# A change to a kernel

A Trainium2 kernel in raw Bass. Each change is traced through the code before it is run; then its result is given, and at the end why.

## The inputs

From the reference program:

~~~python
kernel_name = 'mk_gnn_resnorm_d1_gnn_r32_a27dbc'
_drawn_inputs = setup_inputs
def setup_inputs(seed: int=0):
    np.random.seed(seed)
    _w = jnp.asarray
    def _rec_inputs():
        import jax
        import jax.numpy as jnp
        _gk = jax.random.key(seed)
        x = -0.000202 + 1 * jax.random.normal(jax.random.fold_in(_gk, 1), (25000, 256), jnp.float32)
        src = jax.random.randint(jax.random.fold_in(_gk, 2), (12500,), 0, 25000, jnp.int32)
        dst = jax.random.randint(jax.random.fold_in(_gk, 3), (12500,), 0, 25000, jnp.int32)
        _o = jnp.argsort(dst, stable=True)
        src = src[_o]
        dst = dst[_o]
        edge_attr_256 = -5.16925e-05 + 1.00005 * jax.random.normal(jax.random.fold_in(_gk, 11), (12500, 256), jnp.float32)
        return (x, src, dst, edge_attr_256)
    x, src, dst, edge_attr_256 = _rec_inputs()
    def _L0_gnn_setup():
        import jax, jax.numpy as jnp
        import numpy as np
        N, E, F = (25000, 12500, 256)
        EPS = 1e-05
        def _bn(h, gamma, beta):
            mu = jnp.mean(h, axis=0)
            var = jnp.var(h, axis=0)
            return (h - mu) * jax.lax.rsqrt(var + EPS) * gamma + beta
        key = jax.random.key(seed)
        ks = jax.random.split(key, 8)
        def w(k, shape):
            return jax.random.normal(k, shape, jnp.float32) * 0.05
        return {'x': jax.random.normal(ks[0], (N, F), jnp.float32), 'edge_index': jax.random.randint(ks[1], (2, E), 0, N, dtype=jnp.int32), 'edge_attr': jax.random.normal(ks[2], (E, F), jnp.float32), 'w_full1': w(ks[3], (F, 3 * F)), 'b_full1': jnp.zeros((F,), jnp.float32), 'w_full2': w(ks[4], (F, F)), 'b_full2': jnp.zeros((F,), jnp.float32), 'w_n1': w(ks[5], (F, 3 * F)), 'b_n1': jnp.zeros((F,), jnp.float32), 'w_n2': w(ks[6], (F, F)), 'b_n2': jnp.zeros((F,), jnp.float32), 'gamma_int': jnp.ones((F,), jnp.float32), 'beta_int': jnp.zeros((F,), jnp.float32), 'gamma_bn': jnp.ones((F,), jnp.float32), 'beta_bn': jnp.zeros((F,), jnp.float32)}
    _L0_gnn_all = _L0_gnn_setup()
    _L0_gnn_in = {k: v for k, v in _L0_gnn_all.items() if k in ('w_full1', 'b_full1', 'w_full2', 'b_full2', 'w_n1', 'b_n1', 'w_n2', 'b_n2', 'gamma_int', 'beta_int', 'gamma_bn', 'beta_bn')}
    del _L0_gnn_all
    return {'x': x, 'src': src, 'dst': dst, 'edge_attr_256': edge_attr_256, 'L0_gnn_w_full1': _L0_gnn_in['w_full1'], 'L0_gnn_b_full1': _L0_gnn_in['b_full1'], 'L0_gnn_w_full2': _L0_gnn_in['w_full2'], 'L0_gnn_b_full2': _L0_gnn_in['b_full2'], 'L0_gnn_w_n1': _L0_gnn_in['w_n1'], 'L0_gnn_b_n1': _L0_gnn_in['b_n1'], 'L0_gnn_w_n2': _L0_gnn_in['w_n2'], 'L0_gnn_b_n2': _L0_gnn_in['b_n2'], 'L0_gnn_gamma_int': _L0_gnn_in['gamma_int'], 'L0_gnn_beta_int': _L0_gnn_in['beta_int'], 'L0_gnn_gamma_bn': _L0_gnn_in['gamma_bn'], 'L0_gnn_beta_bn': _L0_gnn_in['beta_bn']}
def setup_inputs(seed=0):
    import zlib
    import numpy as np
    out = dict(_drawn_inputs(seed))
    spreads = {'L0_gnn_b_full1': (0.0, 0.8),
     'L0_gnn_b_full2': (0.0, 0.8),
     'L0_gnn_b_n1': (0.0, 0.295),
     'L0_gnn_b_n2': (0.0, 0.1),
     'L0_gnn_gamma_int': (1.0, 0.6),
     'L0_gnn_beta_int': (0.0, 0.8),
     'L0_gnn_gamma_bn': (1.0, 0.2),
     'L0_gnn_beta_bn': (0.0, 0.1)}
    factors = {}
    for name, (base, spread) in spreads.items():
        noise = np.random.default_rng([zlib.crc32(name.encode()), seed]).standard_normal(out[name].shape)
        drawn = base * np.exp(spread * noise) if base else spread * noise
        out[name] = jnp.asarray(drawn.astype(out[name].dtype))
    for name, factor in factors.items():
        out[name] = (out[name] * factor).astype(out[name].dtype)
    return out
~~~

## The kernel

This version passes the check below. Parts that the changes do not touch are left out, as marked.

~~~python
from contextlib import ExitStack
import concourse.bass as bass
from concourse import mybir
F32 = mybir.dt.float32
F32R = mybir.dt.float32r
I32 = mybir.dt.int32
ALU = mybir.AluOpType
ACT = mybir.ActivationFunctionType
P = 128
EPS = 1e-5
def in_order(eng, body, pieces, ring):
    for first, count in pieces:
        looped = count // ring * ring if count >= 2 * ring else 0
        if looped:
            with eng.Fori(0, looped // ring) as i:
                for u in range(ring):
                    s = first + u
                    body(i * ring + s, s % ring, i + s // ring)
        for s in range(first + looped, first + count):
            body(s, s % ring, s // ring)
def gnn_program(nc, x, src, dst, edge_attr, w_full1, b_full1, w_full2, b_full2,
                w_n1, b_n1, w_n2, b_n2, gamma_int, beta_int, gamma_bn, beta_bn, out):
    N, F = x.shape
    E = edge_attr.shape[0]
    KC = 3 * F // P
    MC = F // P
    TG = 4
    GE = TG * P
    G = E // GE
# ... lines 30 to 32 left out
    NT = (E + P - 1) // P
# ... lines 34 to 36 left out
    assert ZR * P * (G + 1) == TR
    RJ = 5
    NJ = N // P
    C = NJ // RJ
# ... lines 41 to 47 stand in the diff
    hm_dram = nc.dram_tensor("hm_dram", (G + 1, P, HM), F32, kind="Internal").ap()
    table = nc.dram_tensor("node_table", (TR, F), F32, kind="Internal").ap()
    w1 = [w_full1, w_n1]
    w2 = [w_full2, w_n2]
    b1 = [b_full1, b_n1]
    b2 = [b_full2, b_n2]
    H, M = 0, 1
    ctx = ExitStack()
    def sem(name):
        return ctx.enter_context(nc.semaphore(name))
    def rows_of(g):
        return [P] * TG if not (isinstance(g, int) and g == G) else TAIL
    with ctx:
        def keep(name, shape, dt=F32):
            return ctx.enter_context(nc.sbuf_tensor(name, shape, dt))
        bank = ctx.enter_context(nc.psum_tensor("bank", [P, 8, 512], F32))
        ident = keep("ident", [P, P])
        ones = keep("ones", [P, P])
        dst_col = keep("dst_col", [P, (G + 1) * TG])
        scatter_idx = keep("scatter_idx", [P, (G + 1) * TG], I32)
        earlier = keep("earlier", [P, (G + 1) * TG])
        ones_r = keep("ones_r", [P, P], F32R)
        h_scale, h_shift = keep("h_scale", [P, MC]), keep("h_shift", [P, MC])
        hm_kept = ctx.enter_context(ExitStack())
        hm_res = hm_kept.enter_context(nc.sbuf_tensor("hm_res", [P, RG, HM], F32))
# ... lines 73 to 79 left out
        def hm_of(ring, g, slot, part, rows=slice(0, P)):
# ... lines 81 to 84 left out
        def pass_waits(eng, n):
            eng.sem_inc(passed[n], 1)
# ... lines 87 to 101 left out
        with ExitStack() as s1:
            def sb(name, shape, dt=F32):
                return s1.enter_context(nc.sbuf_tensor(name, shape, dt))
# ... lines 105 to 108 left out
            raw = hm_res[:, RG - 2:RG, :].rearrange("p g n -> p (g n)")
            W1 = 2 * MC * 3 * F
            assert W1 + 2 * MC * F <= 2 * HM
            w1_raw = raw[:, 0:W1].rearrange("p (b c k) -> p b c k", b=2, c=MC)
            w2_raw = raw[:, W1:W1 + 2 * MC * F].rearrange("p (b c k) -> p b c k", b=2, c=MC)
# ... lines 114 to 116 left out
            h_stats = sb("h_stats", [P, MC, (G + 1) * 6])
            h_mv = sb("h_mv", [P, MC, 2])
# ... lines 119 to 121 left out
            gamma_c, beta_c = sb("gamma_c", [P, MC]), sb("beta_c", [P, MC])
            drow = sb("drow", [P, 2, GE], I32)
            before = sb("before", [P, GE])
# ... lines 125 to 128 left out
            idx = sb("idx", [P, 2, (G + 1) * TG], I32)
            cur = sb("cur", [P, 2, 2, TG], I32)
            lane = sb("lane", [P, G + 1, TG], I32)
            lane_f = sb("lane_f", [P, (G + 1) * TG])
# ... lines 133 to 139 stand in the diff
            land_x = [sem("land_x0"), sem("land_x1")]
            land_e = [sem("land_e0"), sem("land_e1")]
            drow_in = [sem("drow_in0"), sem("drow_in1")]
            turned, hi_ready, lo_ready = sem("turned"), sem("hi_ready"), sem("lo_ready")
            l1h_done, l1n_step = sem("l1h_done"), sem("l1n_step")
            silu_done, ghi_ready, glo_ready = sem("silu_done"), sem("ghi_ready"), sem("glo_ready")
            l2_done = [sem("l2h_done"), sem("l2n_done")]
            taken = [sem("h_taken"), sem("m_taken")]
            h_counted = sem("h_counted")
            stored = [sem("hm_stored0"), sem("hm_stored1")]
            counted, zeroed = sem("counted"), sem("zeroed")
            stats_done, bn1, idx_step = sem("stats_done"), sem("bn1"), sem("idx_step")
            bn1_var, bn1_std = sem("bn1_var"), sem("bn1_std")
            lane_made = sem("lane_made")
            bank_of = [[0, 1], [2, 3]]
            TURN, L2 = 4, 6
            units = [(1, b, k) for b in range(2) for k in range(KC)] + \
# ... lines 157 to 161 left out
            def _(sp):
# ... lines 163 to 168 left out
                def load_rows(g, slot):
                    rows = rows_of(g)
                    if len(rows) == TG:
                        sp.dma_start(land[:, slot, 2, :, :],
                                     edge_rows(g, 0, GE).rearrange("(t p) f -> p t f", p=P)).then_inc(land_e[slot], 16)
                        sp.dma_start(drow[:, slot, :], dst[bass.ds(g * GE, GE)].rearrange("(o n) -> o n", o=1)
                                     .to_broadcast([P, GE])).then_inc(drow_in[slot], 16)
                    else:
                        for t, r in enumerate(rows):
                            sp.dma_start(land[0:r, slot, 2, t, :], edge_rows(g, t, r)).then_inc(land_e[slot], 16)
# ... lines 179 to 188 stand in the diff
                sp.dma_start(b2b[:, :], b2[M].rearrange("(o f) -> o f", o=1).to_broadcast([P, F])).then_inc(vec_in, 16)
                load_rows(1, 1)
                sp.wait_ge(c_zero, 1)
                def store(g, slot):
                    sp.wait_ge(taken[H], g * 2 + 2)
                    pass_waits(sp, "sp")
                    sp.wait_ge(taken[M], g * 2 + 2)
                    pass_waits(sp, "sp")
                    sp.dma_start(hm_dram[bass.ds(g, 1), :, :].rearrange("o p n -> (o p) n"),
                                 hm[:, slot, :]).then_inc(stored[slot], 16)
                def body(g, slot, turn):
                    sp.dma_start(table[bass.ds(g * (P * ZR), P * ZR), :].rearrange("(p j) f -> p j f", p=P),
                                 zero[:, :].unsqueeze(1).to_broadcast([P, ZR, F])).then_inc(zeroed, 16)
                    if not is_kept(g - 1):
                        store(g - 1, 1 - slot)
                    if not (isinstance(g, int) and g + 2 > G):
                        sp.wait_ge(turned, KC * g + KC)
                        pass_waits(sp, "sp")
                        sp.wait_ge(counted, g + 1)
                        pass_waits(sp, "sp")
                        load_rows(g + 2, slot)
# ... lines 210 to 214 left out
                for t, r in enumerate(TAIL):
                    at = MC * GE + t * F
# ... lines 217 to 221 left out
            def _(pool):
# ... lines 223 to 248 left out
                pool.iota(lane[:, :, :], pattern=[[0, G + 1], [P, TG]], base=N, channel_multiplier=1).then_inc(lane_made, 1)
                def body(g, slot, turn):
                    if not (isinstance(g, int) and g + 2 > G):
                        pool.wait_ge(turned, KC * g + KC)
                        gather(g + 2, slot)
                in_order(pool, body, [(0, 1), (1, G - 4), (G - 3, 2)], 2)
            @block.scalar
            def _(act):
# ... lines 257 to 264 stand in the diff
                    if not (isinstance(g, int) and g == 0):
                        act.wait_ge(l1n_step, KC * g + (k + 1 - KC))
                    act.activation(xT[0][:, k, 0:n], bank[:, TURN + k % 2, 0:n], ACT.Copy).then_inc(hi_ready, 1)
                def silu(g, b):
# ... lines 269 to 278 left out
                def take_h(g, slot, turn):
                    n = GE if len(rows_of(g)) == TG else REST
                    if not is_kept(g) and not (isinstance(g, int) and g < RG + 2):
                        act.wait_ge(h_counted, g - 1)
                        act.wait_ge(stored[slot], (turn - (RG + 1 - slot) // 2) * 16)
                    for c in range(MC):
                        act.wait_ge(l2_done[H], g * 2 + c + 1)
                        act.activation(hm_of(hm, g, slot, slice(c * GE, c * GE + n)), bank[:, L2 + c, 0:n], ACT.Identity,
                                       bias=b2c[:, c:c + 1]).then_inc(taken[H], 1)
                def body(g, slot, turn):
                    silu(g, H)
# ... lines 290 to 299 stand in the diff
            def _(dve):
                dve.wait_ge(idx_in, 64)
                dve.tensor_copy(idx_f[:, :, :], idx_raw[:, :, :]).then_inc(idx_float, 1)
                dve.wait_ge(idx_turned, 1)
                for i in range(2):
                    dve.tensor_copy(idx[:, i, 0:NT], bank[:, 0, i * P:i * P + NT]).then_inc(idx_ready, 1)
                dve.tensor_copy(dst_col[:, 0:NT], bank[:, 0, 0:NT]).then_inc(idx_ready, 1)
                dve.memset(earlier[:, :], 0.0).then_inc(idx_ready, 1)
# ... lines 308 to 316 stand in the diff
                    dve.tensor_tensor(xT[1][:, k, 0:n], bank[:, TURN + k % 2, 0:n],
                                      xT[0][:, k, 0:n].bitcast(F32), ALU.subtract).then_inc(lo_ready, 1)
                def split(g, b):
                    n = GE if len(rows_of(g)) == TG else REST
# ... lines 321 to 329 left out
                def take_m(g, slot):
                    rows = rows_of(g)
                    if len(rows) == TG:
                        for q in range(2):
                            dve.wait_ge(l2_done[M], g * 2 + q + 1)
                            at = MC * GE + 2 * q * F
# ... lines 336 to 338 left out
                    else:
                        dve.wait_ge(l2_done[M], g * 2 + 1)
                        for t, r in enumerate(rows):
                            at = MC * GE + t * F
# ... lines 343 to 345 left out
                def count_h(g, slot):
                    n = GE if len(rows_of(g)) == TG else REST
                    dve.wait_ge(taken[H], g * 2 + 2)
                    pass_waits(dve, "dve")
                    for c in range(MC):
                        last = dve.bn_stats(h_stats[:, c, bass.ds(g * 6, 6)], hm_of(hm, g, slot, slice(c * GE, c * GE + n)))
                    last.then_inc(h_counted, 1)
                def count_earlier(g, slot, turn):
# ... lines 354 to 357 left out
                    at = 0
# ... lines 359 to 365 left out
                    last.then_inc(counted, 1)
                def body(g, slot, turn):
                    split(g, H)
                    if not (isinstance(g, int) and g == 0):
                        take_m(g - 1, 1 - slot)
                        count_h(g - 1, 1 - slot)
# ... lines 372 to 405 stand in the diff
                pe.wait_ge(c_ident, 2)
# ... lines 407 to 419 stand in the diff
                    n_in = 8 if len(rows) == TG else 2 * len(rows)
                    if k == 0:
                        pe.wait_ge(land_x[slot], turn * 128 + 16 * n_in)
                    if k == 2 * F // P:
                        pe.wait_ge(land_e[slot], turn * 16 + (16 if len(rows) == TG else 32))
                    if not (isinstance(g, int) and g == 0 and k < 2):
                        pe.wait_ge(lo_ready, KC * g + k - 1)
                    kind, half = divmod(k, F // P)
# ... lines 428 to 445 left out
                def layer2_h(g):
# ... lines 447 to 458 left out
                def layer2_m(g):
                    rows = rows_of(g)
                    pe.wait_ge(glo_ready, 4 * g + 4)
                    for t, r in enumerate(rows):
# ... lines 463 to 465 left out
                        for k in range(MC):
                            for v, w in ((0, 0), (0, 1), (1, 0)):
                                last = pe.matmul(bank[0:r, L2 + t // 2, (t % 2) * F:(t % 2 + 1) * F],
                                                 g_hl[v][:, M, k, t * P:t * P + r], w2hl[w][:, M, k, :],
                                                 start=(i == 0), stop=(i == 3 * MC - 1))
                                i += 1
                        if t % 2 == 1:
# ... lines 473 to 488 stand in the diff
        with ExitStack() as s2:
            def sb(name, shape, dt=F32):
                return s2.enter_context(nc.sbuf_tensor(name, shape, dt))
            R2 = 4
# ... lines 493 to 507 left out
            def is_first(g, n=1):
                return isinstance(g, int) and g < n
# ... lines 510 to 542 left out
                def body(g, slot, turn):
                    if not is_kept(g):
                        sp.wait_ge(scored, g + 1)
                        pass_waits(sp, "sp")
                        load_h(g + R2, slot)
                    sp.wait_ge(same_ready, g + 1)
                    pass_waits(sp, "sp")
                    load_dst(g + R2, slot)
                    if not is_kept(g):
                        load_m(g + R2, slot)
# ... lines 553 to 585 left out
                def body(g, slot, turn):
                    low(g, slot)
                    if not (isinstance(g, int) and g == G):
                        message(g + 1, (slot + 1) % R2, turn + (slot + 1) // R2)
                        compare(g + 1, (slot + 1) % R2, turn + (slot + 1) // R2)
# ... lines 591 to 622 left out
                def body(g, slot, turn):
                    if not (isinstance(g, int) and g + 1 > G):
                        high(g + 1, slot + 1)
                    if not (isinstance(g, int) and g + 2 > G):
                        score_of(g + 2, (slot + 2) % R2, turn + (slot + 2) // R2)
                    take_sums(g, slot)
# ... lines 629 to 663 left out
                def body(g, slot, turn):
                    if not (isinstance(g, int) and g + 1 > G):
                        turn_scores(g + 1, 1 - slot)
                    combine(g, slot)
# ... lines 668 to 688 left out
        with ExitStack() as s3:
            def sb(name, shape, dt=F32):
                return s3.enter_context(nc.sbuf_tensor(name, shape, dt))
            R = 3
            RT = 2 * R
# ... lines 694 to 706 stand in the diff
            row_var = sb("row_var", [P, RT, RJ])
            row_rstd = sb("row_rstd", [P, RT, RJ])
            row_shift = sb("row_shift", [P, RT, RJ])
            table_v = table[0:NMAIN, :].rearrange("(p c j) f -> p c (j f)", p=P, c=C)
            x_v = x[0:NMAIN, :].rearrange("(p c j) f -> p c (j f)", p=P, c=C)
            out_v = out[0:NMAIN, :].rearrange("(p c j) f -> p c (j f)", p=P, c=C)
            acc2 = sb("acc2", [P, W])
            shift_hl = sb("shift_hl", [64, 2 * F], F32R)
            gamma_row, beta_row = sb("gamma_row", [P, F]), sb("beta_row", [P, F])
            n_scale, n_shift = sb("n_scale", [P, F]), sb("n_shift", [P, F])
            n_mean, n_var = sb("n_mean", [P, F]), sb("n_var", [P, F])
            def chunk(v, c):
                return v[:, bass.ds(c, 1), :].rearrange("p o n -> p (o n)")
# ... lines 720 to 723 left out
            stays = {}
            def chunks_in_order(eng, body):
                for first, count in PIECES:
                    stays["now"] = first < RES
                    in_order(eng, body, [(first, count)], RT)
            def in_res(c):
                return c < RES if isinstance(c, int) else stays["now"]
# ... lines 731 to 737 stand in the diff
            tail_in, sq_ready, sq_summed = sem("tail_in"), sem("sq_ready"), sem("sq_summed")
# ... lines 739 to 766 stand in the diff
            def sums_dve(dve):
                dve.memset(shift_hl[:, :].bitcast(F32), 0.0)
                dve.memset(acc2[:, :], 0.0).then_inc(sq_zero, 1)
                dve.wait_ge(sq_zero, 1)
                def body(c, slot, turn):
                    dve.wait_ge(sq_ready, c + 1)
# ... lines 773 to 811 stand in the diff
            tail_ready, tail_stored, tail_step, tail_std = sem("tail_ready"), sem("tail_stored"), sem("tail_step"), sem("tail_std")
# ... lines 813 to 819 stand in the diff
                def body(c, slot, turn):
                    if not is_first(c, R):
                        sp.wait_ge(y_ready, c - R + 1)
# ... lines 823 to 835 stand in the diff
                sp.wait_ge(tail_stored, 16)
                for i in range(R):
                    sp.wait_ge(out_done[i], 16 * ((C - i + R - 1) // R))
# ... lines 839 to 859 stand in the diff
            def _(dve):
                sums_dve(dve)
                def scale(c, slot, turn):
                    if not in_res(c):
                        dve.wait_ge(t_again[slot], (turn - RES // RT) * 16 + 16)
                    t = kept(c, slot).rearrange("p (j f) -> p j f", f=F)
                    dve.tensor_tensor(t, t, n_scale[:, :].unsqueeze(1).to_broadcast([P, RJ, F]), ALU.mult).then_inc(t_scaled, 1)
# ... lines 867 to 875 stand in the diff
                        elif between:
                            between[j]()
                def variance_steps(c, slot):
                    mean, var = row_mean[:, slot, :], row_var[:, slot, :]
                    def mean_of():
                        dve.wait_ge(y_ready, c + 1)
                        dve.tensor_scalar(mean, row_sum[:, slot, :], 1.0 / F, None, ALU.mult).then_inc(small, 1)
# ... lines 883 to 894 left out
                def invert(c, slot):
                    dve.wait_ge(std_ready, c + 1)
                    dve.reciprocal(row_rstd[:, slot, :], row_var[:, slot, :]).then_inc(inverse, 1)
                def shift_of(c, slot):
                    dve.wait_ge(inverse, c + 1)
                    dve.scalar_tensor_tensor(out=row_shift[:, slot, :], in0=row_mean[:, slot, :], scalar=-1.0,
                                             in1=row_rstd[:, slot, :], op0=ALU.mult, op1=ALU.mult).then_inc(coef, 1)
                def norm(c, slot, turn):
                    dve.wait_ge(coef, c + 1)
                    if not is_first(c, R):
                        dve.wait_ge(out_done[slot % R], turn * 32 + 16 * (slot // R))
                    pass_waits(dve, "dve")
                    for j in range(NA, RJ):
                        last = dve.tensor_scalar(ob[:, slot % R, row(j)], kept(c, slot, row(j)), row_rstd[:, slot, j:j + 1],
                                                 row_shift[:, slot, j:j + 1], ALU.mult, ALU.add)
                    last.then_inc(normed_dve, 1)
                def body(c, slot, turn):
# ... lines 912 to 915 left out
                        scale(c + 1, (slot + 1) % RT, turn + (slot + 1) // RT)
                    if not is_first(c, 2):
                        shift_of(*two_back)
                    relu_add(c, slot, [] if is_first(c, 1) else variance_steps(c - 1, (slot + RT - 1) % RT))
# ... lines 920 to 941 stand in the diff
                link(dve.tensor_tensor(tt, tt, tail_x[0:n, :], ALU.add))
                link(dve.scalar_tensor_tensor(out=tt, in0=tt, scalar=0.0, in1=tail_x[0:n, :],
                                              op0=ALU.max, op1=ALU.add, accum_out=total))
# ... lines 945 to 948 left out
                link(dve.scalar_tensor_tensor(out=var, in0=squares, scalar=1.0 / F, in1=var, op0=ALU.mult, op1=ALU.subtract))
                dve.tensor_scalar(var, var, 0.0, EPS, ALU.max, ALU.add).then_inc(tail_var, 1)
                dve.wait_ge(tail_std, 1)
# ... lines 952 to 957 stand in the diff
                def squares(c, slot):
                    act.wait_ge(y_ready, c + 1)
                    if not is_first(c, 1):
                        act.wait_ge(y_squared, c)
                    pass_waits(act, "act")
# ... lines 963 to 969 left out
                def norm(c, slot, turn):
                    act.wait_ge(coef, c + 1)
                    if not is_first(c, R):
                        act.wait_ge(out_done[slot % R], turn * 32 + 16 * (slot // R))
                    pass_waits(act, "act")
                    for j in range(NA):
                        last = act.activation(ob[:, slot % R, row(j)], kept(c, slot, row(j)), ACT.Identity,
                                              bias=row_shift[:, slot, j:j + 1], scale=row_rstd[:, slot, j:j + 1])
                    last.then_inc(normed, 1)
                def put(c, slot):
                    act.wait_ge(normed, c + 1)
                    act.wait_ge(normed_dve, c + 1)
                    pass_waits(act, "act")
                    act.dma_start(chunk(out_v, c), ob[:, slot % R, :]).then_inc(out_done[slot % R], 16)
                def body(c, slot, turn):
                    if not is_first(c, 3):
                        put(c - 3, (slot + RT - 3) % RT)
                    if not is_first(c, 2):
                        norm(c - 2, (slot + RT - 2) % RT, turn - (1 if slot < 2 else 0))
# ... lines 989 to 994 stand in the diff
                root(C - 1, (C - 1) % RT)
# ... lines 996 to 1004 stand in the diff
def kernel(**inputs):
    import numpy as np
    import concourse.bacc as bacc
# ... lines 1008 to 1019 left out
~~~

## The check

Each version is built for the chip and then run in the instruction-level simulator with its race detector on. The run must end, and the outputs must be finite and agree with the reference within bounds. A version can fail by a data race, a semaphore race, a deadlock, NaN or inf, wrong values, a read of memory that it has not written, or a refusal by the build. The simulator fills memory that was never written with NaN and refuses most reads of bytes that still belong to an earlier tile. The race detector takes semaphore waits and drains, with what follows from them, as order. Queue order serves between TensorE's matmuls and transposes, except in the row-tile case below; on another engine it does not order a compute instruction's write after an earlier compute instruction's read, whatever the distance. It also counts as data races, when nothing orders them, two engines on one PSUM bank and 32-partition quadrant, reads included; two matmuls from different row tiles of one tiling mode into one bank and quadrant; and two Pool instructions in which different Q7 cores both read or both write the same 16 partitions, the cores being counted from each operand's start partition. A wait on an engine's compute instruction covers its earlier compute instructions. Most reads of SBUF or PSUM bytes last written under another tensor's name are refused, padding included.

## Change 1, to the kernel above

~~~diff
--- before.py
+++ after.py
@@ -41,7 +41,8 @@
     assert C * RJ == NJ
     NTAIL = N - NJ * P
     NMAIN = NJ * P
-    RES = 24
+    RES = 30
+    STREAM = C - RES
     HM = MC * GE + TG * F
     RG = 9
     assert RG % 2 == 1 and RG + 4 < G
@@ -133,7 +134,7 @@
             dup = sb("dup", [P, (G + 1) * TG])
             c_ident, c_ones, c_mask = sem("c_ident"), sem("c_ones"), sem("c_mask")
             c_zero, c_idx = sem("c_zero"), sem("c_idx")
-            idx_in, w_in, vec_in = sem("idx_in"), sem("w_in"), sem("vec_in")
+            idx_in, w1_in, w2_in, vec_in = sem("idx_in"), sem("w1_in"), sem("w2_in"), sem("vec_in")
             idx_float, idx_turned, idx_ready = sem("idx_float"), sem("idx_turned"), sem("idx_ready")
             w_turned, w_hi, w_lo = sem("w_turned"), sem("w_hi"), sem("w_lo")
             cur_ready = sem("cur_ready")
@@ -179,10 +180,12 @@
                         sp.dma_start(drow[:, slot, 0:REST], dst[G * GE:E].rearrange("(o n) -> o n", o=1)
                                      .to_broadcast([P, REST])).then_inc(drow_in[slot], 16)
                 for b in range(2):
-                    sp.dma_start(w1_raw[:, b, :, :], w1[b].rearrange("(c m) k -> m c k", m=P)).then_inc(w_in, 16)
+                    sp.dma_start(w1_raw[:, b, :, :], w1[b].rearrange("(c m) k -> m c k", m=P)).then_inc(w1_in, 16)
+                for b in range(2):
+                    sp.dma_start(w2_raw[:, b, :, :], w2[b].rearrange("(c m) k -> m c k", m=P)).then_inc(w2_in, 16)
+                sp.wait_ge(land_x[0], 16)
                 load_rows(0, 0)
                 for b in range(2):
-                    sp.dma_start(w2_raw[:, b, :, :], w2[b].rearrange("(c m) k -> m c k", m=P)).then_inc(w_in, 16)
                     sp.dma_start(b1c[:, b, :], b1[b].rearrange("(c m) -> m c", m=P), allow_slow_non_contiguous=True).then_inc(vec_in, 16)
                 for to, v in ((b2c, b2[H]), (gamma_c, gamma_int), (beta_c, beta_int)):
                     sp.dma_start(to[:, :], v.rearrange("(c m) -> m c", m=P), allow_slow_non_contiguous=True).then_inc(vec_in, 16)
@@ -257,8 +260,7 @@
                 for u, (layer, b, k) in enumerate(units):
                     act.wait_ge(w_turned, u + 1)
                     to = (w1hl if layer == 1 else w2hl)[0][:, b, k, :]
-                    act.activation(to, bank[:, TURN + u % 2, 0:F], ACT.Copy).then_inc(w_hi, 1)
-                act.wait_ge(vec_in, 16 * 6)
+                    act.activation(to, bank[:, TURN + u % 4, 0:F], ACT.Copy).then_inc(w_hi, 1)
                 def round_chunk(g, k):
                     n = GE if len(rows_of(g)) == TG else REST
                     act.wait_ge(turned, KC * g + k + 1)
@@ -290,10 +292,15 @@
                     if not (isinstance(g, int) and g == G):
                         for k in range(KC):
                             round_chunk(g + 1, k)
-                    silu(g, M)
-                    take_h(g, slot, turn)
+                    if isinstance(g, int) and g == G:
+                        take_h(g, slot, turn)
+                        silu(g, M)
+                    else:
+                        silu(g, M)
+                        take_h(g, slot, turn)
                 for k in range(KC):
                     round_chunk(0, k)
+                act.wait_ge(vec_in, 16 * 6)
                 groups_in_order(act, body, [(0, 1), (1, RG - 1), (RG, 1), (RG + 1, G - 2 - RG), (G - 1, 2)], 2)
                 bn_std(act, h_mv[:, :, 1], bn1_var, bn1_std)
             @block.vector
@@ -308,9 +315,8 @@
                 for u, (layer, b, k) in enumerate(units):
                     dve.wait_ge(w_hi, u + 1)
                     hl = w1hl if layer == 1 else w2hl
-                    dve.tensor_tensor(hl[1][:, b, k, :], bank[:, TURN + u % 2, 0:F],
+                    dve.tensor_tensor(hl[1][:, b, k, :], bank[:, TURN + u % 4, 0:F],
                                       hl[0][:, b, k, :].bitcast(F32), ALU.subtract).then_inc(w_lo, 1)
-                dve.wait_ge(vec_in, 16 * 6)
                 def rest_chunk(g, k):
                     n = GE if len(rows_of(g)) == TG else REST
                     dve.wait_ge(hi_ready, KC * g + k + 1)
@@ -372,34 +378,41 @@
                     if not (isinstance(g, int) and g == G):
                         for k in range(KC):
                             rest_chunk(g + 1, k)
-                    split(g, M)
-                    count_earlier(g, slot, turn)
+                    if isinstance(g, int) and g == G:
+                        count_earlier(g, slot, turn)
+                        count_h(g, slot)
+                        receivers()
+                        dve.wait_ge(h_counted, G + 1)
+                        for c in range(MC):
+                            last = dve.bn_aggr(h_mv[:, c, :], h_stats[:, c, :])
+                        last.then_inc(stats_done, 1)
+                        split(g, M)
+                        dve.wait_ge(stats_done, 1)
+                        bn_coefficients(dve, h_mv[:, :, 0], h_mv[:, :, 1], gamma_c[:, :], beta_c[:, :], h_scale[:, :],
+                                        h_shift[:, :], bn1, bn1_var, bn1_std)
+                        take_m(g, slot)
+                    else:
+                        split(g, M)
+                        count_earlier(g, slot, turn)
+                def receivers():
+                    dve.wait_ge(lane_made, 1)
+                    dve.wait_ge(counted, G + 1)
+                    steps = [
+                        lambda: dve.tensor_copy(lane_f[:, :], lane[:, :, :].rearrange("p g t -> p (g t)")),
+                        lambda: dve.tensor_scalar(dup[:, :], earlier[:, :], 0.0, None, ALU.is_gt),
+                        lambda: dve.tensor_tensor(lane_f[:, 0:NT], lane_f[:, 0:NT], dst_col[:, 0:NT], ALU.subtract),
+                        lambda: dve.tensor_tensor(lane_f[:, 0:NT], lane_f[:, 0:NT], dup[:, 0:NT], ALU.mult),
+                        lambda: dve.tensor_tensor(scatter_idx[:, 0:NT], lane_f[:, 0:NT], dst_col[:, 0:NT], ALU.add),
+                    ]
+                    for i, step in enumerate(steps):
+                        step().then_inc(idx_step, 1)
+                        dve.wait_ge(idx_step, i + 1)
                 for k in range(KC):
                     rest_chunk(0, k)
+                dve.wait_ge(vec_in, 16 * 6)
                 dve.wait_ge(c_mask, 2)
                 dve.wait_ge(idx_ready, 4)
                 groups_in_order(dve, body, [(0, 1), (1, RG - 1), (RG, 1), (RG + 1, G - 2 - RG), (G - 1, 2)], 2)
-                count_h(G, G % 2)
-                take_m(G, G % 2)
-                dve.wait_ge(lane_made, 1)
-                dve.wait_ge(counted, G + 1)
-                steps = [
-                    lambda: dve.tensor_copy(lane_f[:, :], lane[:, :, :].rearrange("p g t -> p (g t)")),
-                    lambda: dve.tensor_scalar(dup[:, :], earlier[:, :], 0.0, None, ALU.is_gt),
-                    lambda: dve.tensor_tensor(lane_f[:, 0:NT], lane_f[:, 0:NT], dst_col[:, 0:NT], ALU.subtract),
-                    lambda: dve.tensor_tensor(lane_f[:, 0:NT], lane_f[:, 0:NT], dup[:, 0:NT], ALU.mult),
-                    lambda: dve.tensor_tensor(scatter_idx[:, 0:NT], lane_f[:, 0:NT], dst_col[:, 0:NT], ALU.add),
-                ]
-                for i, s in enumerate(steps):
-                    s().then_inc(idx_step, 1)
-                    dve.wait_ge(idx_step, i + 1)
-                dve.wait_ge(h_counted, G + 1)
-                for c in range(MC):
-                    last = dve.bn_aggr(h_mv[:, c, :], h_stats[:, c, :])
-                last.then_inc(stats_done, 1)
-                dve.wait_ge(stats_done, 1)
-                bn_coefficients(dve, h_mv[:, :, 0], h_mv[:, :, 1], gamma_c[:, :], beta_c[:, :], h_scale[:, :], h_shift[:, :],
-                                bn1, bn1_var, bn1_std)
             @block.tensor
             def _(pe):
                 pe.wait_ge(idx_float, 1)
@@ -407,13 +420,15 @@
                 for i in range(2):
                     last = pe.transpose(bank[:, 0, i * P:i * P + NT], idx_f[0:NT, i, :], ident[0:NT, 0:NT])
                 last.then_inc(idx_turned, 1)
-                pe.wait_ge(w_in, 64)
+                pe.wait_ge(w1_in, 32)
                 for u, (layer, b, k) in enumerate(units):
-                    if u >= 2:
-                        pe.wait_ge(w_lo, u - 1)
+                    if u == units.index((2, 0, 0)):
+                        pe.wait_ge(w2_in, 32)
+                    if u >= 4:
+                        pe.wait_ge(w_lo, u - 3)
                     for c in range(MC):
                         raw = (w1_raw if layer == 1 else w2_raw)[:, b, c, k * P:(k + 1) * P]
-                        last = pe.transpose(bank[:, TURN + u % 2, c * P:(c + 1) * P], raw, ident[:, :])
+                        last = pe.transpose(bank[:, TURN + u % 4, c * P:(c + 1) * P], raw, ident[:, :])
                     last.then_inc(w_turned, 1)
                 def turn_chunk(g, k, slot, turn):
                     rows = rows_of(g)
@@ -473,16 +488,21 @@
                             last.then_inc(l2_done[M], 1)
                 def body(g, slot, turn):
                     for k in range(KC):
+                        if isinstance(g, int) and g == 0 and k + 2 < KC:
+                            turn_chunk(0, k + 2, 0, 0)
                         layer1(g, H, k)
                     if not (isinstance(g, int) and g == 0):
                         layer2_m(g - 1)
+                    if isinstance(g, int) and g == G:
+                        layer2_h(g)
                     for k in range(KC):
                         layer1(g, M, k)
                         if not (isinstance(g, int) and g == G):
                             turn_chunk(g + 1, k, 1 - slot, turn + slot)
-                    layer2_h(g)
+                    if not (isinstance(g, int) and g == G):
+                        layer2_h(g)
                 pe.wait_ge(w_lo, len(units))
-                for k in range(KC):
+                for k in range(2):
                     turn_chunk(0, k, 0, 0)
                 in_order(pe, body, [(0, 1), (1, G - 2), (G - 1, 2)], 2)
                 layer2_m(G)
@@ -694,13 +714,13 @@
             W = RJ * F
             assert RES % RT == 0
             res = sb("res", [P, RES, W])
-            tr = sb("tr", [P, RT, W])
             xr = sb("xr", [P, R, W])
             ob = sb("ob", [P, R, W])
             unread = sb("unread", [P, W], mybir.dt.bfloat16)
             tail_t = sb("tail_t", [P, F])
             tail_x = sb("tail_x", [P, F])
             tail_o = sb("tail_o", [P, F])
+            tail_v = sb("tail_v", [P, 5])
             row_sum = sb("row_sum", [P, RT, RJ])
             row_sq = sb("row_sq", [P, RT, RJ])
             row_mean = sb("row_mean", [P, RT, RJ])
@@ -731,7 +751,7 @@
             def kept(c, slot, part=slice(0, W)):
                 if in_res(c):
                     return res[:, bass.ds(c, 1), part].rearrange("p o n -> p (o n)")
-                return tr[:, slot % RT, part]
+                return res[:, RES - RT + slot, part]
             def row(j):
                 return slice(j * F, (j + 1) * F)
             t_in = [sem(f"t_in{i}") for i in range(RT)]
@@ -739,28 +759,33 @@
             rows_in, tail_sq, sq_zero = sem("rows_in"), sem("tail_sq"), sem("sq_zero")
             n_step, shift_ready = sem("n_step"), sem("shift_ready")
             cols_ready, bn2, bn2_var, bn2_std = sem("cols_ready"), sem("bn2"), sem("bn2_var"), sem("bn2_std")
+            SQ = 7
+            def chunk_of(s):
+                return s + RES if is_first(s, STREAM) else s - STREAM
+            def summed(s, slot):
+                if is_first(s, STREAM):
+                    return res[:, RES - RT + slot, :]
+                return res[:, bass.ds(s - STREAM, 1), :].rearrange("p o n -> p (o n)")
             def sums_sp(sp):
                 sp.dma_start(tail_t[0:NTAIL, :], table[NMAIN:N, :]).then_inc(tail_in, 16)
                 sp.dma_start(tail_x[0:NTAIL, :], x[NMAIN:N, :]).then_inc(tail_in, 16)
                 for to, v in ((gamma_row, gamma_bn), (beta_row, beta_bn)):
                     sp.dma_start(to[:, :], v.rearrange("(o f) -> o f", o=1).to_broadcast([P, F])).then_inc(rows_in, 16)
-                def body(c, slot, turn):
-                    if not is_first(c, RT):
-                        sp.wait_ge(sq_ready, c - RT + 1)
-                        pass_waits(sp, "sp")
-                    sp.dma_start(kept(c, slot), chunk(table_v, c)).then_inc(t_in[slot], 16)
-                stays["now"] = True
-                in_order(sp, body, [(0, RT), (RT, RES - RT)], RT)
-                stays["now"] = False
-                in_order(sp, body, [(RES, C - RES)], RT)
+                def body(s, slot, turn):
+                    if is_first(s, STREAM) and s >= RT:
+                        sp.wait_ge(sq_ready, s - RT + 1)
+                    sp.dma_start(summed(s, slot), chunk(table_v, chunk_of(s))).then_inc(t_in[slot], 16)
+                in_order(sp, body, [(0, STREAM), (STREAM, RES - RT)], RT)
+                sp.wait_ge(sq_ready, STREAM)
+                in_order(sp, body, [(C - RT, RT)], RT)
             def sums_act(act):
-                def body(c, slot, turn):
+                def body(s, slot, turn):
                     act.wait_ge(t_in[slot], turn * 16 + 16)
-                    if not is_first(c, R):
-                        act.wait_ge(sq_summed, c - R + 1)
+                    if not is_first(s, R):
+                        act.wait_ge(sq_summed, s - R + 1)
                     pass_waits(act, "act")
-                    act.activation(ob[:, slot % R, :], kept(c, slot), ACT.Square).then_inc(sq_ready, 1)
-                chunks_in_order(act, body)
+                    act.activation(ob[:, slot % R, :], summed(s, slot), ACT.Square).then_inc(sq_ready, 1)
+                in_order(act, body, [(0, STREAM), (STREAM, RES)], RT)
                 act.wait_ge(tail_in, 32)
                 act.activation(tail_o[0:NTAIL, :], tail_t[0:NTAIL, :], ACT.Square).then_inc(tail_sq, 1)
                 bn_std(act, n_var[:, :], bn2_var, bn2_std)
@@ -773,39 +798,39 @@
                     if not is_first(c, 1):
                         dve.wait_ge(sq_summed, c)
                     dve.tensor_tensor(acc2[:, :], acc2[:, :], ob[:, slot % R, :], ALU.add).then_inc(sq_summed, 1)
-                chunks_in_order(dve, body)
+                in_order(dve, body, [(0, STREAM), (STREAM, RES)], RT)
                 dve.wait_ge(rows_in, 32)
                 dve.wait_ge(cols_ready, 1)
                 dve.tensor_scalar(n_mean[:, :], bank[:, CS, 0:F], 1.0 / N, None, ALU.mult).then_inc(n_step, 1)
                 dve.wait_ge(n_step, 1)
                 dve.tensor_tensor(n_var[:, :], n_mean[:, :], n_mean[:, :], ALU.mult).then_inc(n_step, 1)
                 dve.wait_ge(n_step, 2)
-                dve.scalar_tensor_tensor(out=n_var[:, :], in0=bank[:, 1, 0:F], scalar=1.0 / N, in1=n_var[:, :],
+                dve.scalar_tensor_tensor(out=n_var[:, :], in0=bank[:, SQ, 0:F], scalar=1.0 / N, in1=n_var[:, :],
                                          op0=ALU.mult, op1=ALU.subtract).then_inc(n_step, 1)
                 dve.wait_ge(n_step, 3)
                 bn_coefficients(dve, n_mean[:, :], n_var[:, :], gamma_row[:, :], beta_row[:, :],
                                 n_scale[:, :], n_shift[:, :], bn2, bn2_var, bn2_std)
-                for half in range(2):
-                    to = slice(half * F, (half + 1) * F)
-                    for r in (0, 32):
-                        last = dve.tensor_copy(shift_hl[r:r + 1, to], n_shift[r:r + 1, :])
+                def twice(t, r):
+                    return t[r:r + 1, :].rearrange("p (h f) -> p h f", f=F)
+                def n_shift_twice(r):
+                    return n_shift[r:r + 1, :].unsqueeze(1).to_broadcast([1, 2, F])
+                for r in (0, 32):
+                    last = dve.tensor_copy(twice(shift_hl, r), n_shift_twice(r))
                 last.then_inc(n_step, 1)
                 dve.wait_ge(n_step, 4)
-                for half in range(2):
-                    to = slice(half * F, (half + 1) * F)
-                    last = dve.tensor_tensor(shift_hl[32:33, to], n_shift[32:33, :],
-                                             shift_hl[32:33, to].bitcast(F32), ALU.subtract)
-                last.then_inc(shift_ready, 1)
+                dve.tensor_tensor(twice(shift_hl, 32), n_shift_twice(32),
+                                  twice(shift_hl, 32).bitcast(F32), ALU.subtract).then_inc(shift_ready, 1)
             def sums_pe(pe):
                 pe.wait_ge(tail_sq, 1)
-                pe.matmul(bank[:, 1, 0:F], ones[0:NTAIL, :], tail_o[0:NTAIL, :], start=True, stop=False)
+                pe.matmul(bank[:, SQ, 0:F], ones[0:NTAIL, :], tail_o[0:NTAIL, :], start=True, stop=False)
                 pe.wait_ge(sq_summed, C)
                 for j in range(RJ):
-                    last = pe.matmul(bank[:, 1, 0:F], ones[:, :], acc2[:, row(j)], start=False, stop=(j == RJ - 1))
+                    last = pe.matmul(bank[:, SQ, 0:F], ones[:, :], acc2[:, row(j)], start=False, stop=(j == RJ - 1))
                 last.then_inc(cols_ready, 1)
             x_in = [sem(f"x_in{i}") for i in range(R)]
             t_again = [sem(f"t_again{i}") for i in range(RT)]
             t_scaled, z_ready, normed_dve = sem("t_scaled"), sem("z_ready"), sem("normed_dve")
+            rest_ready = sem("rest_ready")
             y_ready, y_squared, small = sem("y_ready"), sem("y_squared"), sem("small")
             var_ready, std_ready, inverse, coef, normed = sem("var_ready"), sem("std_ready"), sem("inverse"), sem("coef"), sem("normed")
             out_done = [sem(f"out_done{i}") for i in range(R)]
@@ -813,7 +838,8 @@
             tail_var = sem("tail_var")
             block = s3.enter_context(nc.Block())
             XB = [0, 3]
-            NA = 3
+            ZP = (RJ - 1) * F
+            NA = 4
             @block.sync
             def _(sp):
                 sums_sp(sp)
@@ -823,13 +849,10 @@
                         pass_waits(sp, "sp")
                     sp.dma_start(xr[:, slot % R, :], chunk(x_v, c)).then_inc(x_in[slot % R], 16)
                     if not in_res(c):
-                        if isinstance(c, int) and c < RES + RT:
-                            sp.wait_ge(sq_ready, C)
-                        else:
-                            sp.wait_ge(normed, c - RT + 1)
-                            sp.wait_ge(normed_dve, c - RT + 1)
+                        sp.wait_ge(normed, c - RT + 1)
+                        sp.wait_ge(normed_dve, c - RT + 1)
                         pass_waits(sp, "sp")
-                        sp.dma_start(tr[:, slot, :], chunk(table_v, c)).then_inc(t_again[slot], 16)
+                        sp.dma_start(kept(c, slot), chunk(table_v, c)).then_inc(t_again[slot], 16)
                 chunks_in_order(sp, body)
                 sp.wait_ge(tail_ready, 1)
                 sp.dma_start(out[NMAIN:N, :], tail_o[0:NTAIL, :]).then_inc(tail_stored, 16)
@@ -839,21 +862,21 @@
             @block.tensor
             def _(pe):
                 sums_pe(pe)
-                pe.wait_ge(shift_ready, 1)
                 def body(c, slot, turn):
                     pe.wait_ge(x_in[slot % R], turn * 32 + 16 * (slot // R) + 16)
                     if not is_first(c, 2):
                         pe.wait_ge(y_ready, c - 1)
-                    for b in range((W + 511) // 512):
-                        n = min(512, W - b * 512)
-                        o = bank[:, XB[slot % 2] + b, 0:n]
-                        pe.matmul(o, ident[:, :], xr[:, slot % R, b * 512:b * 512 + n], start=True, stop=False)
-                        pe.matmul(o, ones_r[0:64, :], shift_hl[:, 0:n], start=False, stop=False)
+                    parts = [(XB[slot % 2] + b, b * 512, min(512, W - b * 512)) for b in range((W + 511) // 512)]
+                    for b, at, n in parts:
+                        pe.matmul(bank[:, b, 0:n], ident[:, :], xr[:, slot % R, at:at + n], start=True, stop=False)
+                    if is_first(c, 1):
+                        pe.wait_ge(shift_ready, 1)
+                    for b, at, n in parts:
+                        last = pe.matmul(bank[:, b, 0:n], ones_r[0:64, :], shift_hl[:, 0:n], start=False, stop=(at + n > ZP))
                     pe.wait_ge(t_scaled, c + 1)
-                    for b in range((W + 511) // 512):
-                        n = min(512, W - b * 512)
-                        last = pe.matmul(bank[:, XB[slot % 2] + b, 0:n], ident[:, :], kept(c, slot, slice(b * 512, b * 512 + n)),
-                                         start=False, stop=True)
+                    for b, at, n in parts:
+                        if at + n <= ZP:
+                            last = pe.matmul(bank[:, b, 0:n], ident[:, :], kept(c, slot, slice(at, at + n)), start=False, stop=True)
                     last.then_inc(z_ready, 1)
                 chunks_in_order(pe, body)
             @block.vector
@@ -867,9 +890,13 @@
                 def relu_add(c, slot, between):
                     z = bank[:, XB[slot % 2]:XB[slot % 2] + 3, :].rearrange("p b n -> p (b n)")
                     dve.wait_ge(z_ready, c + 1)
+                    rest = kept(c, slot, slice(ZP, W))
+                    dve.tensor_tensor(rest, rest, z[:, ZP:W], ALU.add).then_inc(rest_ready, 1)
                     for j in range(RJ):
-                        last = dve.scalar_tensor_tensor(out=kept(c, slot, row(j)), in0=z[:, row(j)], scalar=0.0,
-                                                        in1=xr[:, slot % R, row(j)],
+                        if j == RJ - 1:
+                            dve.wait_ge(rest_ready, c + 1)
+                        last = dve.scalar_tensor_tensor(out=kept(c, slot, row(j)), in0=z[:, row(j)] if j < RJ - 1 else rest,
+                                                        scalar=0.0, in1=xr[:, slot % R, row(j)],
                                                         op0=ALU.max, op1=ALU.add, accum_out=row_sum[:, slot, j:j + 1])
                         if j == RJ - 1:
                             last.then_inc(y_ready, 1)
@@ -920,22 +947,13 @@
                     if not is_first(c, 2):
                         norm(*two_back, turn - (1 if slot < 2 else 0))
                 scale(0, 0, 0)
-                chunks_in_order(dve, body)
-                for step in variance_steps(C - 1, (C - 1) % RT):
-                    step()
-                for c in (C - 2, C - 1):
-                    invert(c, c % RT)
-                    shift_of(c, c % RT)
-                    norm(c, c % RT, c // RT)
                 n = NTAIL
                 s = [0]
                 def link(ins):
                     s[0] += 1
                     ins.then_inc(tail_step, 1)
                     dve.wait_ge(tail_step, s[0])
-                dve.wait_ge(normed, C)
-                dve.wait_ge(normed_dve, C)
-                total, squares, mean, var, rstd = (v[0:n, 0, 0:1] for v in (row_sum, row_sq, row_mean, row_var, row_rstd))
+                total, squares, mean, var, rstd = (tail_v[0:n, i:i + 1] for i in range(5))
                 tt = tail_t[0:n, :]
                 link(dve.tensor_tensor(tt, tt, n_scale[0:n, :], ALU.mult))
                 link(dve.tensor_tensor(tt, tt, n_shift[0:n, :], ALU.add))
@@ -952,6 +970,13 @@
                 link(dve.reciprocal(rstd, var))
                 link(dve.tensor_scalar(tt, tt, mean, None, ALU.subtract))
                 dve.tensor_scalar(tail_o[0:n, :], tt, rstd, None, ALU.mult).then_inc(tail_ready, 1)
+                chunks_in_order(dve, body)
+                for step in variance_steps(C - 1, (C - 1) % RT):
+                    step()
+                for c in (C - 2, C - 1):
+                    invert(c, c % RT)
+                    shift_of(c, c % RT)
+                    norm(c, c % RT, c // RT)
             @block.scalar
             def _(act):
                 sums_act(act)
@@ -989,6 +1014,9 @@
                     if not is_first(c, 1):
                         root(c - 1, (slot + RT - 1) % RT)
                     squares(c, slot)
+                act.wait_ge(tail_var, 1)
+                v = tail_v[0:NTAIL, 3:4]
+                act.activation(v, v, ACT.Sqrt).then_inc(tail_std, 1)
                 chunks_in_order(act, body)
                 norm(C - 2, (C - 2) % RT, (C - 2) // RT)
                 put(C - 3, (C - 3) % RT)
@@ -996,9 +1024,6 @@
                 norm(C - 1, (C - 1) % RT, (C - 1) // RT)
                 put(C - 2, (C - 2) % RT)
                 put(C - 1, (C - 1) % RT)
-                act.wait_ge(tail_var, 1)
-                v = row_var[0:NTAIL, 0, 0:1]
-                act.activation(v, v, ACT.Sqrt).then_inc(tail_std, 1)
 _INS = ['x', 'src', 'dst', 'edge_attr_256', 'L0_gnn_w_full1', 'L0_gnn_b_full1', 'L0_gnn_w_full2', 'L0_gnn_b_full2',
         'L0_gnn_w_n1', 'L0_gnn_b_n1', 'L0_gnn_w_n2', 'L0_gnn_b_n2', 'L0_gnn_gamma_int', 'L0_gnn_beta_int',
         'L0_gnn_gamma_bn', 'L0_gnn_beta_bn']
~~~

### Trace

1. The hunks, in order.
- `RES` 24→30, `STREAM = C - RES`. `w_in` is split into `w1_in` and `w2_in`.
- Stage 1 sync: w2 loads move ahead, and `sp.wait_ge(land_x[0], 16)` is added before `load_rows(0, 0)`.
- Scalar/Vector/Tensor weight turning: `TURN + u % 2` → `u % 4` (banks 4..7); the `vec_in` waits move past chunk 0.
- Last group G: `take_h` before `silu(g, M)`; Vector counts, `receivers`, `bn_aggr`, `split`, coefficients and `take_m` are reordered; Tensor issues `layer2_h(G)` earlier and interleaves `turn_chunk(0, k + 2)`.
- Stage 3 buffers: `tr` goes, `tail_v` comes, and `kept` streams in `res[RES - RT + slot]`.
- Sums: visit order s, `chunk_of`, `summed`; squares in bank `SQ = 7`; `shift_hl` made with broadcasts.
- Main pass: `ZP`, `NA = 4`, `rest_ready`; the sync reload waits are reduced; Tensor skips the last part; the tail moves ahead of the chunks on Vector and Scalar.

2. Sizes. N = 25000 gives NJ = 195, C = 39, NTAIL = 40, W = 1280. RES = 30 is divisible by RT = 6, and STREAM = 9. E = 12500 gives G = 24, REST = 212. Before, `res` + `tr` held 24 + 6 chunks; now `res` holds 30. Growth is the 20 bytes of `tail_v`.

3. Weight turning. Unit u = 4 reuses bank 4 after `pe.wait_ge(w_lo, 1)`, the Vector read of unit 0; Scalar's read precedes that through `w_hi`. Unit 6 waits for `w_lo` 3, the release of unit 2 in bank 6. The first layer-2 unit waits for `w2_in` 32, the full total of its two DMAs, and `w1_in` 32 is also a full total. After the units, `pe.wait_ge(w_lo, len(units))` frees all four banks.

4. Group 0 on Tensor. Chunks 0 and 1 are turned first; then chunk 2 waits for `lo_ready` 1, chunk 3 for 2, chunk 5 for 4. Scalar and Vector run their six chunk-0 steps with no wait on layer 1 (`g == 0` skips `l1n_step`). No cycle results.

5. Last group. Scalar: silu H, `take_h`, silu M. Tensor: layer1 H, `layer2_m(23)`, `layer2_h(24)`, layer1 M. Vector: split H, `take_m(23)`, `count_h(23)`, `count_earlier`, `count_h(24)` waiting for `taken[H]` 50. That needs `layer2_h(24)`, which Tensor issues before layer1 M. `bn_coefficients` needs Scalar's `bn_std` after silu M, and Vector has issued `split(g, M)` by then. `take_m(24)` follows. Progress holds on the printed lines. G is an int here because the piece `(G - 1, 2)` is unrolled.

6. The new `sp.wait_ge(land_x[0], 16)`. For a full group Tensor waits `turn * 128 + 16 * n_in` with n_in = 8, so slot 0's semaphore receives eight increments of 16 for group 0. Can several of these be in flight when sync waits for 16? The gather body is left out. If they are issued back to back, partial increments of different DMAs can make up 16, so no particular DMA is proved. The wait guards no buffer read, yet its form is a wait that different increments can meet. It cannot be settled as the only evidence.

7. Sums loads on sync, s = 0..8. Slots are 0,1,2,3,4,5,0,1,2, into `res[24 + slot]`. s = 6, 7, 8 wait for `sq_ready` 1, 2, 3. The squares of s = 0, 1, 2 have read their slots, so the bytes are safe.

8. Sums loads, s = 9..32. The body condition is `is_first(s, STREAM) and s >= RT`; for s >= 9 it is false, so no wait at all. s = 9 has slot 3, writes `res[0]`, and increments `t_in[3]` by 16. The destination bytes are fresh. The semaphore is not: s = 3 also increments `t_in[3]`. The last sync wait was `sq_ready` 3, proving only s = 0, 1, 2. Has s = 3 landed when s = 9 is issued? No line says so. The loop goes on with s = 15, 21, 27, all on `t_in[3]`, with no wait either.

9. The consumer: `act.wait_ge(t_in[slot], turn * 16 + 16)`. For s = 3 it is `t_in[3] >= 16`, for s = 9 it is 32. With s = 3 and s = 9 in flight together, 16 can be eight engine completions of one and eight of the other. The Trainium skill's DMA page states exactly this: two DMAs in flight sharing one semaphore let a wait for one be met by early completions of the next, and it asks for one semaphore per in-flight slot. The same page says completion is not FIFO per issuing engine, so the sync queue does not rescue it.

10. Was this closed before? The old body had `sp.wait_ge(sq_ready, c - RT + 1)` for every c >= RT. That proved the previous DMA of the slot had been waited for and squared before the next was issued. The removed wait was what separated increments of one `t_in`. The later `sp.wait_ge(sq_ready, STREAM)` stands before s = 33 only. By then s = 27 on slot 3 may still be in flight, so s = 33 shares too. A Square could also read unlanded bytes as a consequence.

11. Streaming in the main pass. c = 30 has slot 0 and `kept` is `res[24]`. It waits for `normed` 25 and `normed_dve` 25, so chunk 24 is finished in both halves. c = 38, slot 2, reuses `res[26]` after chunk 32. `t_again` is separated by these waits.

12. Tensor main pass. Parts are (bank, 0, 512), (bank, 512, 512), (bank, 1024, 256). The third ends at 1280 > 1024 with stop on the shift matmul; the first two stop on `kept`. Vector adds columns 1024:1280 into `rest` after `z_ready`, which follows `t_scaled`, and the last row waits for `rest_ready` c + 1. Values and order agree.

13. Early x matmuls of c = 0 write banks 0..2 before `shift_ready`, while Vector reads `CS` and bank 7. `SQ` at 7 is clear; the definition of `CS` is left out.

14. Tail. Vector computes in `tail_v` before the chunks, and Scalar takes the square root before its chunks. `tail_in` reaches Vector through `tail_sq` and `cols_ready`. Scalar's `tail_var` wait does not depend on the chunks, so no deadlock. Writing `tail_o` comes after Tensor's read, through `cols_ready`.

15. Weighing. The `t_in` sharing is present on the printed lines, independent of omitted text: different DMAs' increments can satisfy `t_in[3] >= 16`. The `land_x[0]` wait is a probable second instance, met even earlier. Both are semaphore faults; an actual stale read would be a consequence. The forecast is a semaphore race.

Verdict before the run: it fails with a semaphore race (chance of passing: 6 in 100).

### Result

The version failed with a semaphore race.

~~~text
SemaphoreRace: SP (I-62) waits for semaphore $120 land_x0 >= 16, which can be met by Pool (I-299) (incremented it to 16) and also by Pool (I-320) (incremented it to 128): on hardware the wait may pass after either.
~~~

## Trying a fix

Step 6 suspected it: SP (I-62) counts 16 on land_x0 while Pool's eight gathers (I-299 to I-320) carry it to 128, so 16 names none. Only 128 does. Steps 8 to 10 found the same slip on `t_in`, so every reload from `RT` on needs its `sq_ready` wait.

~~~diff
--- before.py
+++ after.py
@@ -184,5 +184,5 @@
                 for b in range(2):
                     sp.dma_start(w2_raw[:, b, :, :], w2[b].rearrange("(c m) k -> m c k", m=P)).then_inc(w2_in, 16)
-                sp.wait_ge(land_x[0], 16)
+                sp.wait_ge(land_x[0], 128)
                 load_rows(0, 0)
                 for b in range(2):
@@ -773,6 +773,7 @@
                     sp.dma_start(to[:, :], v.rearrange("(o f) -> o f", o=1).to_broadcast([P, F])).then_inc(rows_in, 16)
                 def body(s, slot, turn):
-                    if is_first(s, STREAM) and s >= RT:
+                    if not is_first(s, RT):
                         sp.wait_ge(sq_ready, s - RT + 1)
+                        pass_waits(sp, "sp")
                     sp.dma_start(summed(s, slot), chunk(table_v, chunk_of(s))).then_inc(t_in[slot], 16)
                 in_order(sp, body, [(0, STREAM), (STREAM, RES - RT)], RT)
~~~

At 128 all eight gathers of group 0 are counted; group 2's follow `turned`, which needs `land_e[0]`, loaded after this wait. The gathers likely need nothing that sync issues later, so no cycle. Each `t_in` slot now has one load outstanding, as before the change. The bank order, the resident layout and the early tail stay. Left-out lines, such as `CS` or the gather body, may still hide a second fault. Chance of passing: 85 in 100.

The patched version passed the check.

The run confirms that the two hunks together pass; neither was tested alone, and the patched version was not run on a chip. The first hunk removes the reported race, since only all eight increments make 128; on a chip that wait probably guarded nothing, so this hunk likely mends only what the check counts. The second keeps two loads from being in flight on one `t_in`. The patch gives up overlap: `load_rows(0, 0)` now waits for all eight gathers, and the resident sums loads are held back again. Separate semaphores for those loads would be another place to mend. The forecast guesses at the left-out gather body.

## Why change 1 failed

A wait that different increments can meet is a semaphore race: that rule comes from the message. A partial total over several DMAs whose increments nothing orders is such a wait. Before the change sync had no such wait before `load_rows(0, 0)`; Tensor's wait for the rows of group 0 takes the full total, `turn * 128 + 16 * n_in`.

On a chip this wait looks harmless. It only paces `load_rows(0, 0)` and what follows it on sync; the printed DMAs of `load_rows(0, 0)` fill part 2 of `land` and `drow` and read nothing that the gathers write. The gather's destinations are left out, so checker only is likely, not proved.

The trace in hindsight. The forecast was right. It leaned on another cause: step 15 rests on `t_in` and calls the reported wait "a probable second instance". Step 6 had the reported mechanism but left it open with "It cannot be settled as the only evidence"; the result settles it. The gather body it lacked was left out; step 13 also rested on the unseen `CS`.

The `t_in` fault of steps 8 to 10 recounts correctly. The message does not report it, so the result does not judge it, and the patched version lacks it, since s = 9 there waits for `sq_ready` 4.

To carry over. When a change adds a wait on a semaphore that several in-flight DMAs increment, compare its value with the full total of those DMAs, even if the wait only paces issue. When it removes a wait between two DMAs that share a semaphore, check that the earlier has been waited for before the later is issued.
